# A change to a kernel

A Trainium2 kernel in raw Bass. Each change is traced through the code before it is run; then its result is given, and at the end why.

## The inputs

The reference program's inputs, by name, type and shape:

~~~text
L0_attn_x: float32 [8, 512, 128]
L0_attn_w_qkv: float32 [384, 128]
L0_attn_w_out: float32 [128, 128]
L0_ffn_ln1_g: float32 [128]
L0_ffn_ln1_b: float32 [128]
L0_ffn_ln2_g: float32 [128]
L0_ffn_ln2_b: float32 [128]
L0_ffn_w_qkv: float32 [128, 384]
L0_ffn_w_o: float32 [128, 128]
L0_ffn_w_gate: float32 [128, 8]
L0_ffn_w1: float32 [8, 128, 512]
L0_ffn_b1: float32 [8, 512]
L0_ffn_w2: float32 [8, 512, 128]
L0_ffn_b2: float32 [8, 128]
~~~

## The kernel

This version passes the check below. Parts that the changes do not touch are left out, as marked.

~~~python
from contextlib import ExitStack
import numpy as np
import concourse.bass as bass
from concourse import mybir
F32 = mybir.dt.float32
BF16 = mybir.dt.bfloat16
U32 = mybir.dt.uint32
I32 = mybir.dt.int32
ALU = mybir.AluOpType
ACT = mybir.ActivationFunctionType
AX_X = mybir.AxisListType.X
P = 128
B, T, C = 8, 512, 128
NT = T // P
H, HD = 16, 8
SCALE = float(HD) ** -0.5
EPS = 1e-5
E, F = 8, 512
FT = F // P
TOP = 2
NEG = -3e38
N = B * T
WEIGHT, PLACE = C, C + 1
ROW = C + 2
CHOICES = TOP * NT
BLK = 2 * P
BLT = BLK // P
BLOCKS = TOP * N // BLK + E
SEG = N + BLK
SEG_BLOCKS = N // BLK
SPARE = BLOCKS - TOP * N // BLK
TABLE_ROWS = E * SEG + SPARE * BLK
DEPTH = 8
W_DEPTH = 4
PACK_W1, PACK_W2, PACK_B1, PACK_B2 = 0, F, F + FT * C, F + FT * C + FT
PACK = PACK_B2 + C
LOCAL, CAUSAL = 0, 1
UNITS = 2 * B
GROUP = 4
GROUPS = H // GROUP
VW = 16
QUAD = 32
PARTS = 3
Q_SLOTS = (slice(0, 3), slice(3, 6, 2), slice(4, 5))
K_SLOTS = (slice(2, 5), slice(0, 6, 5), slice(1, 2))
SLOTS = 7
STACK_ROWS = SLOTS * HD
SHIFT_ROWS = tuple(d * SLOTS + SLOTS - 1 for d in range(2))
CHUNKS = {
# ... lines 50 to 52 left out
STEPS = {layer: GROUPS * len(CHUNKS[layer]) for layer in CHUNKS}
RING = 2 * GROUP
def max_banks(layer):
    out = []
    for g in range(GROUPS):
        for i in range(NT):
            first = max(0, i - 1) * P if layer == LOCAL else 0
            keys = (i + 1) * P - first
            heads = T // keys
            out += [(i, h, heads, first, keys) for h in range(g * GROUP, (g + 1) * GROUP, heads)]
    return out
BANKS = {layer: max_banks(layer) for layer in (LOCAL, CAUSAL)}
JOBS = {
    LOCAL: {0: ("v",), 1: ("xt",), 2: ("qk",), 3: ("t0", "t1"), 4: ("t2", "t3"), 5: ("on",), 6: ("shift", "out")},
    CAUSAL: {0: ("v",), 2: ("xt",), 3: ("qk",), 4: ("t0", "t1"), 5: ("t2", "t3"), 6: ("on",), 7: ("out",), 9: ("xf", "shift"),
             10: ("route",), 11: ("rank",)},
}
MAX_STEPS = {LOCAL: range(0, 6), CAUSAL: range(0, 9)}
SEGMENTS = [(-2, 0), (-1, 0), (0, 0), (1, 0), (2, 2), (6, 0), (7, 0), (8, 0), (9, 0), (10, 2), (14, 0), (15, 0), (16, 0)]
def floor0(n):
    return max(0, n) if isinstance(n, int) else n
class Iteration:
    def __init__(self, pair, rep):
        self.pair, self.parity, self.rep = pair, rep % 2, rep
        self.layer_now = self.layer(0)
        self.steps = STEPS[self.layer_now]
    def exists(self, off):
        return 0 <= self.rep + off < UNITS
    def layer(self, off):
        return LOCAL if self.rep + off < B else CAUSAL
    def unit(self, off):
        return self.pair * 2 + (self.parity + off)
    def batch(self, off):
        return self.unit(off) - (0 if self.layer(off) == LOCAL else B)
    def slot(self, off):
        return (self.parity + off) % 2
    def same_parity_before(self, off):
        return self.pair + (self.parity + off) // 2
    def before(self, off, local, causal):
        if self.layer(off) == LOCAL:
            return self.unit(off) * local
        return self.batch(off) * causal + B * local
    def jobs(self, step):
        return JOBS[self.layer_now].get(step, ())
    def banks_at(self, step):
        if not self.exists(1) or step not in MAX_STEPS[self.layer_now]:
            return range(0)
        n, steps = len(BANKS[self.layer(1)]), MAX_STEPS[self.layer_now]
        k = step - steps[0]
        return range(n * k // len(steps), n * (k + 1) // len(steps))
def build(nc, x, w_qkv1, w_out1, g1, b1, g2, b2, w_qkv2, w_o2, w_gate, w1, bias1, w2, bias2, out):
    ctx = ExitStack()
    with ctx:
        def sb(name, shape, dt=F32):
            return ctx.enter_context(nc.sbuf_tensor(name, shape, dt))
        def sem(name):
            return ctx.enter_context(nc.semaphore(name))
        tokens = sb("tokens", [P, B, NT, C])
        resid = sb("resid", [P, B, NT, C])
        pack = sb("pack", [P, E, PACK])
# ... lines 113 to 122 left out
        parts = [sb(f"parts_{s}", [P, PARTS, T], BF16) for s in "qk"]
        rest = [sb(f"rest_{s}", [P, T]) for s in "qk"]
# ... lines 125 to 133 left out
        o_norm = sb("o_norm", [P, NT, C])
# ... lines 135 to 174 left out
        wq1_raw, wo1_raw, bias1_raw = raw[:, 0:3, :], raw[:, 3, :], rest[1][0:E * FT, 0:C]
        hidden = probs
        def words(stack):
            return stack[:, :, :].rearrange("p h t -> p (h t)").bitcast(F32)
# ... lines 179 to 183 left out
        def bank(name):
            return ctx.enter_context(nc.psum_tensor(name, [P, T], F32))
# ... lines 186 to 188 left out
        misc = [bank(f"misc{i}") for i in range(2)]
        hidden_ps = score_ps + max_ps
        y_ps = o_ps
        scratch = nc.dram_tensor("parts_dram", (2, 2, H, STACK_ROWS, T), BF16, kind="Internal").ap()
        table = nc.dram_tensor("rows_dram", (TABLE_ROWS, ROW), F32, kind="Internal").ap()
        outputs = nc.dram_tensor("outputs_dram", (TOP * N, C), F32, kind="Internal").ap()
        attn_w = sem("attn_w")
        moe_w = sem("moe_w")
        tokens_in = sem("tokens_in")
        consts = sem("consts")
        zeroed = sem("zeroed")
        va_cleared = sem("va_cleared")
        pool_zeroed = sem("pool_zeroed")
# ... lines 202 to 206 left out
        h_ready = sem("h_ready")
        xt_ps, xt_sb = sem("xt_ps"), sem("xt_sb")
        q_ps, k_ps = sem("q_ps"), sem("k_ps")
        part0 = [sem(f"part0_{s}") for s in "qk"]
        rest_ready = [sem(f"rest_{s}_ready") for s in "qk"]
        part1 = [sem(f"part1_{s}") for s in "qk"]
        part2 = [sem(f"part2_{s}") for s in "qk"]
        stored = [sem(f"stored_{s}") for s in "qk"]
# ... lines 215 to 226 left out
        ont_ps, ont_sb = sem("ont_ps"), sem("ont_sb")
        proj_ps, y_ready = sem("proj_ps"), sem("y_ready")
        LN = {}
# ... lines 230 to 232 left out
        sum_ready = sem("sum_ready")
# ... lines 234 to 250 left out
        block_ps, biased, block_done = sem("block_ps"), sem("biased"), sem("block_done")
        y_out = [sem(f"y_out{i}") for i in range(DEPTH)]
        y_in = sem("y_in")
        pair_sum, final_sum = sem("pair_sum"), sem("final_sum")
        result_ready, result_out = sem("result_ready"), sem("result_out")
        ROUTE = ("vals", "idx", "idf", "eq0", "eq1", "sum", "w0")
        PLACING = ("at", "next", "own", "sum", "rows")
        PAIRS = FT // 2
        ATTN_LOADS = 16 * 10
        HALVES = 2
        MOE_LOADS = 16 * (2 + E)
        STEPS_ALL = B * (STEPS[LOCAL] + STEPS[CAUSAL])
        CHUNKS_ALL = GROUP * STEPS_ALL
        BANKS_ALL = B * (len(BANKS[LOCAL]) + len(BANKS[CAUSAL]))
        def chunks_before(it, off):
            return it.before(off, GROUP * STEPS[LOCAL], GROUP * STEPS[CAUSAL])
        def steps_before(it, off):
            return it.before(off, STEPS[LOCAL], STEPS[CAUSAL])
        def banks_before(it, off):
            return it.before(off, len(BANKS[LOCAL]), len(BANKS[CAUSAL]))
        dve_stands, pool_stands, sp_stands = sem("dve_stands"), sem("pool_stands"), sem("sp_stands")
        def run(eng, iteration):
            for first, pairs in SEGMENTS:
                if not pairs:
                    iteration(Iteration(first // 2, first))
                    continue
                with eng.Fori(first // 2, first // 2 + pairs) as pair:
                    iteration(Iteration(pair, first))
                    iteration(Iteration(pair, first + 1))
        def loads(turn, like, off, depth=DEPTH):
            return turn * (DEPTH // depth) + ((like % DEPTH - off) // depth + 1)
        def run_blocks(eng, stage):
            for n in range(DEPTH):
                stage(n, n, 0)
            with eng.Fori(1, BLOCKS // DEPTH) as turn:
                for i in range(DEPTH):
                    stage(turn * DEPTH + i, DEPTH + i, turn)
            for n in range(BLOCKS, BLOCKS + 2):
                stage(n, n, n // DEPTH)
        def run_rows(eng, row):
            row(0, (0, 1))
            with eng.Fori(1, B // HALVES - 1) as b:
                row(b, (0, b + 1))
            with eng.Fori(B // HALVES - 1, B - 1) as b:
                row(b, (1, b + 1))
            row(B - 1, None)
        block = ctx.enter_context(nc.Block())
        @block.sync
        def _(sp):
            def by_slot(p, side):
                return scratch[p, side].rearrange("h (d s) t -> (h d) s t", s=SLOTS)
            def load_tokens(it, off):
                p = it.slot(off)
                sp.wait_ge(xt_ps, floor0(it.unit(off - 1)))
                sp.dma_start(h_in[p][:, :, :], x[it.batch(off)].rearrange("(t p) c -> p t c", p=P)).then_inc(h_loaded[p], 16)
            def store_parts(it, off):
                p = it.slot(off)
                for side, slots in ((0, Q_SLOTS), (1, K_SLOTS)):
                    sp.wait_ge(part2[side], it.unit(off + 1))
                    for g in range(GROUPS):
                        sp.wait_ge(qk_loaded[p][g], floor0(it.same_parity_before(off) * 32))
                    sp.sem_inc(sp_stands, 1)
                    for part in range(PARTS):
                        place = by_slot(p, side)[:, slots[part], :]
                        sp.dma_start(place, parts[side][:, part, :].unsqueeze(1).to_broadcast(place.shape)).then_inc(stored[side], 16)
            def load_group(it, off, g):
                p = it.slot(off)
                for side in range(2):
                    sp.wait_ge(stored[side], it.unit(off + 1) * (16 * PARTS))
                sp.sem_inc(sp_stands, 1)
                if it.exists(off - 2):
                    types = len(CHUNKS[it.layer(off - 2)])
                    sp.wait_ge(scores_ready, chunks_before(it, off - 2) + (g + 1) * types * GROUP)
                    sp.sem_inc(sp_stands, 1)
                heads = slice(g * GROUP, (g + 1) * GROUP)
                for side, stack in ((0, q_st[p]), (1, k_st[p])):
                    sp.dma_start(stack[0:STACK_ROWS, heads, :], scratch[p, side, heads].rearrange("h r t -> r h t")).then_inc(qk_loaded[p][g], 16)
            def write_shift(it, off):
                p = it.slot(off)
                sp.wait_ge(lo_ready, it.unit(off + 1))
                for g in range(GROUPS):
                    sp.wait_ge(qk_loaded[p][g], (it.same_parity_before(off) + 1) * 32)
                for row, shift in zip(SHIFT_ROWS, (shift_hi, shift_lo)):
                    sp.dma_start(q_st[p][row:row + 1, :, :], shift[:, :]).then_inc(shift_in[p], 16)
            def iteration(it):
                if it.exists(2) and it.layer(2) == LOCAL:
                    load_tokens(it, 2)
                if it.exists(0) and it.layer(0) == LOCAL:
                    e = it.unit(0)
                    sp.dma_start(pack[:, e, PACK_W2:PACK_B1].rearrange("p (f c) -> p f c", c=C),
                                 w2[e].rearrange("(f p) c -> p f c", p=P)).then_inc(moe_w, 16)
                    share = table.rearrange("(n p r) c -> n p r c", n=B, p=P)
                    sp.dma_start(share[it.unit(0)], spare_row.unsqueeze(1).to_broadcast([P, TABLE_ROWS // (B * P), ROW])
                                 ).then_inc(spared, 16)
                if it.exists(2):
                    store_parts(it, 2)
                    for g in range(GROUPS - 1):
                        load_group(it, 2, g)
                if it.exists(1):
                    write_shift(it, 1)
                if it.exists(2):
                    load_group(it, 2, GROUPS - 1)
            sp.wait_ge(consts, 1)
            for p in range(2):
                for side, constant in ((0, zeros_b), (1, ones_b)):
                    sp.dma_start(by_slot(p, side)[:, SLOTS - 1, :], constant).then_inc(shift_rows, 16)
            sp.wait_ge(shift_rows, 64)
            sp.wait_ge(zeroed, 2)
            sp.wait_ge(pool_zeroed, 2)
            sp.wait_ge(consts, 4)
            run(sp, iteration)
            sp.wait_ge(setup_sb, 1)
            sp.wait_ge(moe_w, MOE_LOADS)
            sp.wait_ge(scores_ready, CHUNKS_ALL)
            sp.wait_ge(planned, 1)
            sp.wait_ge(rows_out, B * CHOICES * 16)
            def stage(n, like, turn):
                if like >= BLOCKS:
                    return
                i, w = like % DEPTH, like % W_DEPTH
                if like >= DEPTH:
                    sp.wait_ge(y_out[i], turn * (BLT * 16))
                    sp.sem_inc(sp_stands, 1)
                first = nc.values_load(block_row[0:1, bass.ds(n, 1)], engines=[mybir.EngineType.SP], min_val=0,
                                       max_val=TABLE_ROWS - BLK)
                sp.dma_start(block_x[i], table[bass.ds(first, BLK), :].rearrange("(t p) c -> p t c", p=P)).then_inc(x_in[i], 16)
                if like >= W_DEPTH:
                    sp.wait_ge(block_done, n - (W_DEPTH - 1))
                    sp.sem_inc(sp_stands, 1)
                expert = nc.values_load(block_expert[0:1, bass.ds(n, 1)], engines=[mybir.EngineType.SP], min_val=0, max_val=E - 1)
                sp.dma_start(block_w[w], pack[:, bass.ds(expert, 1), :].rearrange("p e w -> p (e w)")).then_inc(w_in[w], 16)
            run_blocks(sp, stage)
            for done in y_out:
# ... lines 384 to 392 left out
        def _(pool):
# ... lines 394 to 415 left out
            nc.gpsimd.memset(tri_b[:, :], 1.0)
            nc.gpsimd.memset(not_after[:, :, :], 1.0).then_inc(consts, 1)
            nc.gpsimd.iota(next_row[:, :], pattern=[[SEG, E]], base=0, channel_multiplier=0, allow_small_or_imprecise_dtypes=True)
            nc.gpsimd.iota(block_from[:, :, :], pattern=[[SEG, E], [BLK, SEG_BLOCKS]], base=0, channel_multiplier=0,
# ... lines 420 to 422 left out
            nc.gpsimd.iota(places[:, :, :, :], pattern=[[T, B], [N, TOP], [P, NT]], base=0, channel_multiplier=1)
            pool.wait_ge(consts, 5)
            nc.gpsimd.affine_select(out=tri_b[:, :], in_=tri_b[:, :], compare_op=ALU.is_ge, fill=0.0, base=-1,
                                    pattern=[[1, P]], channel_multiplier=-1)
            nc.gpsimd.affine_select(out=not_after[:, :, :], in_=not_after[:, :, :], compare_op=ALU.is_ge, fill=0.0, base=0,
                                    pattern=[[1, E], [-1, E]], channel_multiplier=0).then_inc(consts, 1)
            def send(b, j):
                if j == 0:
                    pool.wait_ge(placing, (b + 1) * len(PLACING))
                    pool.wait_ge(rows_copied, b + 1)
                    pool.wait_ge(rows_ready, b + 1)
                    pool.wait_ge(spared, B * 16)
                    pool.sem_inc(pool_stands, 1)
                nc.gpsimd.indirect_dma_start(out=table[:, :], out_offset=bass.IndirectOffsetOnAxis(ap=row_at[:, j:j + 1], axis=0),
                                             in_=rows[:, j // NT, j % NT, :], in_offset=None, bounds_check=TABLE_ROWS - 1,
                                             oob_is_err=False).then_inc(rows_out, 16)
            def root(kind, n):
                pool.wait_ge(LN[kind][2], n + 1)
                _, _, var_eps, rstd = norm_sb[kind]
                nc.gpsimd.tensor_tensor(rstd[:, :], var_eps[:, :], neg_half[:, :], ALU.pow).then_inc(LN[kind][3], 1)
            def iteration(it):
                types = len(CHUNKS[it.layer_now])
                for k in range(it.steps):
                    def roots():
                        if k == (0 if it.layer_now == LOCAL else 1) and it.exists(2) and it.layer(2) == CAUSAL:
                            root("h", it.batch(2))
                        if "out" in it.jobs(k - 1) and it.exists(-1):
                            root("x1" if it.layer(-1) == LOCAL else "moe", it.batch(-1))
                    if not it.exists(0):
                        roots()
                    if it.exists(0):
                        chunk = CHUNKS[it.layer_now][k % types]
                        own = [col for _, _, _, col in chunk]
                        ahead = [col + P for _, _, n, col in chunk if it.layer_now == LOCAL and n > P]
                        for c in range(GROUP):
                            n = k * GROUP + c
                            if c == 2:
                                roots()
                            pool.wait_ge(exp_done, chunks_before(it, 0) + n + 1)
                            pool.sem_inc(pool_stands, 1)
                            for columns, sign in ((own, 1), (ahead, -1)):
                                if not columns:
                                    continue
                                step = columns[-1] - columns[0] or P
                                view = probs[:, n % RING, columns[0]:columns[-1] + P]
                                if len(columns) > 1:
                                    view = probs[:, n % RING, :].rearrange("p (n q) -> p n q", q=P)[
                                        :, columns[0] // P:columns[-1] // P + 1:step // P, :]
                                    pattern = [[0, len(columns)], [sign, P]]
                                else:
                                    pattern = [[sign, P]]
                                last = nc.gpsimd.affine_select(out=view, in_=view, compare_op=ALU.is_ge, fill=0.0, base=0,
                                                               pattern=pattern, channel_multiplier=-sign)
                            last.then_inc(masked, 1)
                    if "qk" in it.jobs(k - 1) and it.exists(2):
                        for side in range(2):
                            pool.wait_ge(part1[side], it.unit(3))
                            nc.gpsimd.tensor_tensor(parts[side][:, 2, :], rest[side][:, :], parts[side][:, 1, :],
                                                    ALU.subtract).then_inc(part2[side], 1)
                    if it.exists(-2) and it.layer(-2) == CAUSAL and k < NT:
                        for r in range(TOP):
                            send(it.batch(-2), k * TOP + r)
# ... lines 485 to 487 left out
            def stage(m, like, turn):
                if like < 2:
                    return
                n, i = m - 2, like % 2
                pool.wait_ge(block_done, n + 1)
                pool.sem_inc(pool_stands, 1)
                for t in range(BLT):
                    place = block_x[(like - 2) % DEPTH][:, t, PLACE:ROW].bitcast(U32)
                    nc.gpsimd.indirect_dma_start(out=outputs[:, :], out_offset=bass.IndirectOffsetOnAxis(ap=place, axis=0),
                                                 in_=block_y[i][:, t, :], in_offset=None, bounds_check=TOP * N - 1,
                                                 oob_is_err=False).then_inc(y_out[(like - 2) % DEPTH], 16)
            run_blocks(pool, stage)
            def both(half, b):
                pool.wait_ge(y_in, (half + 1) * 32)
                nc.gpsimd.tensor_tensor(tokens[:, b, :, :], tokens[:, b, :, :], second[:, b, :, :], ALU.add).then_inc(pair_sum, 1)
            def row(b, then):
                if then:
                    both(*then)
                root("final", b)
            both(0, 0)
            run_rows(pool, row)
        @block.scalar
        def _(act):
            act.dma_start(wq1_raw, w_qkv1.rearrange("(s o) c -> o s c", o=P)).then_inc(attn_w, 16)
            act.dma_start(wo1_raw, w_out1).then_inc(attn_w, 16)
            act.dma_start(bias1_raw, bias1.rearrange("e (f p) -> (e f) p", p=P)).then_inc(attn_w, 16)
            act.dma_start(wq_sb[1][:, :], w_qkv2).then_inc(attn_w, 16)
            act.dma_start(wo_sb[1][:, :], w_o2).then_inc(attn_w, 16)
            act.dma_start(wg_sb[:, :], w_gate).then_inc(attn_w, 16)
            for i, v in enumerate((g1, b1, g2, b2)):
                act.dma_start(norms[:, i:i + 1], v.unsqueeze(1)).then_inc(attn_w, 16)
            act.dma_start(tokens[:, :, :, :].rearrange("p b t c -> p (b t) c"),
                          x.rearrange("b (t p) c -> p (b t) c", p=P)).then_inc(tokens_in, 16)
            act.wait_ge(setup_ps, 2)
            nc.scalar.activation(wq_sb[0][:, :], misc[0][:, 0:3 * C], ACT.Copy)
            nc.scalar.activation(wo_sb[0][:, :], misc[1][:, 0:C], ACT.Copy)
            nc.scalar.activation(pack[:, :, PACK_B1:PACK_B2], misc[1][:, C:C + E * FT].rearrange("p (e f) -> p e f", f=FT),
                                 ACT.Copy).then_inc(setup_sb, 1)
            act.dma_start(pack[:, :, PACK_W1:PACK_W2], w1.rearrange("e d f -> d e f")).then_inc(moe_w, 16)
            act.dma_start(pack[:, :, PACK_B2:PACK], bias2.unsqueeze(0).to_broadcast([P, E, C])).then_inc(moe_w, 16)
            def copy_o(it, off, g):
                types = len(CHUNKS[it.layer(off)])
                act.wait_ge(pv_done, steps_before(it, off) + (g + 1) * types)
                act.wait_ge(ot_ps, floor0(it.unit(off - 1) * NT))
                nc.scalar.activation(o_t[it.slot(off)][:, g, :], o_ps[g % 2][:, :], ACT.Copy).then_inc(o_copied, 1)
            def take(it, k):
# ... lines 534 to 538 left out
                if "on" in it.jobs(k) and it.exists(-1):
                    act.wait_ge(ont_ps, it.unit(0))
                    act.wait_ge(proj_ps, floor0(it.unit(-1)))
                    if it.exists(-2) and it.layer(-2) == CAUSAL:
                        act.wait_ge(logits_ps, it.batch(-1))
                    nc.scalar.activation(o_norm_t[:, :], misc[0][:, :], ACT.Copy).then_inc(ont_sb, 1)
                if "xt" in it.jobs(k) and it.exists(2):
# ... lines 546 to 561 left out
                if it.exists(-1) and it.layer(-1) == CAUSAL:
                    if "xf" in it.jobs(k):
                        act.wait_ge(xf_ps, it.batch(0))
                        act.wait_ge(proj_ps, it.unit(0))
                        nc.scalar.activation(moe_in_t[:, :], misc[1][:, :], ACT.Identity, scale=norms[:, 2:3],
# ... lines 567 to 573 left out
            def iteration(it):
                types = len(CHUNKS[it.layer_now])
                for k in range(it.steps):
                    if not it.exists(0):
                        take(it, k)
                    if it.exists(0):
                        width = sum(n for _, _, n, _ in CHUNKS[it.layer_now][k % types])
                        for c in range(GROUP):
                            n = k * GROUP + c
                            if c == 2:
                                take(it, k)
                            act.wait_ge(scores_ready, chunks_before(it, 0) + n + 1)
                            act.wait_ge(pv_done, floor0(steps_before(it, 0) + (k - 1)))
                            nc.scalar.activation(probs[:, n % RING, 0:width], score_ps[n % 2][:, 0:width], ACT.Exp,
                                                 scale=SCALE).then_inc(exp_done, 1)
# ... lines 589 to 591 left out
            def stage(m, like, turn):
                if 1 <= like <= BLOCKS:
                    n, i, w = m - 1, (like - 1) % 2, (like - 1) % W_DEPTH
                    if like >= 3:
                        act.wait_ge(block_ps, n - 1)
                    for f in range(FT):
                        if f % 2 == 0:
                            act.wait_ge(hidden_filled, n * PAIRS + (f // 2 + 1))
                        nc.scalar.activation(hidden[:, i * FT + f, 0:BLK], hidden_ps[2 * i + f // 2][:, f % 2 * BLK:(f % 2 + 1) * BLK],
                                             ACT.Gelu_apprx_tanh, bias=block_w[w][:, PACK_B1 + f:PACK_B1 + f + 1]).then_inc(hidden_ready, 1)
                if like < BLOCKS:
                    act.wait_ge(bx_ps, m + 1)
                    if like >= 2:
                        act.wait_ge(hidden_filled, (m - 1) * PAIRS)
                    nc.scalar.activation(block_xt[like % 2], misc[like % 2][:, 0:BLK], ACT.Identity, scale=norms[:, 2:3],
                                         bias=norms[:, 3:4]).then_inc(bx_sb, 1)
            run_blocks(act, stage)
            def row(b, then):
                act.wait_ge(result_ready, b + 1)
                act.dma_start(out[b].rearrange("(t p) c -> p t c", p=P), tokens[:, b, :, :]).then_inc(result_out, 16)
            run_rows(act, row)
        @block.vector
        def _(dve):
# ... lines 615 to 621 left out
            def norm_stats(kind, n, source, ready):
                stats_done, mean_done, var_done, _ = LN[kind]
                stats, mean_var, var_eps, _ = norm_sb[kind]
                dve.wait_ge(ready, n)
                for t in range(NT):
                    last = nc.vector.bn_stats(stats[:, t, :], source[:, t, :])
                last.then_inc(stats_done, 1)
                dve.wait_ge(stats_done, n + 1)
                dve.sem_inc(dve_stands, 1)
                for t in range(NT):
                    last = nc.vector.bn_aggr(mean_var[:, t, :], stats[:, t, :])
                last.then_inc(mean_done, 1)
                dve.wait_ge(mean_done, n + 1)
                nc.vector.tensor_scalar(var_eps[:, :], mean_var[:, :, 1], EPS, None, ALU.add).then_inc(var_done, 1)
            def norm_apply(kind, n, source, target, ready):
                _, mean_var, _, rstd = norm_sb[kind]
                dve.wait_ge(LN[kind][3], n + 1)
                for t in range(NT):
                    last = nc.vector.tensor_scalar(target[:, t, :], source[:, t, :], mean_var[:, t, 0:1], rstd[:, t:t + 1],
                                                   ALU.subtract, ALU.mult)
                last.then_inc(ready, 1)
            def divide(it, t):
# ... lines 644 to 646 left out
                dve.wait_ge(ot_ps, n + 1)
                nc.vector.reciprocal(inv_sum[:, :].unsqueeze(2), o_view[:, :, HD:HD + 1]).then_inc(inv_ready, 1)
                dve.wait_ge(inv_ready, n + 1)
                dve.wait_ge(ont_ps, floor0(it.unit(-1)))
                if it.exists(-2):
                    if it.layer(-2) == LOCAL:
                        dve.wait_ge(x1_ready, it.batch(-1) if it.layer(-1) == LOCAL else B)
                    else:
                        dve.wait_ge(moe_in_ready, it.batch(-1))
                nc.vector.tensor_tensor(o_norm[:, t, :].rearrange("p (h d) -> p h d", d=HD), o_view[:, :, 0:HD],
                                        inv_sum[:, :].unsqueeze(2).to_broadcast([P, H, HD]), ALU.mult).then_inc(on_ready, 1)
            def finish(it):
                dve.wait_ge(proj_ps, it.unit(0))
                b = it.batch(-1)
                proj = misc[1][:, :].rearrange("p (t c) -> p t c", c=C)
                if it.layer(-1) == LOCAL:
                    dve.wait_ge(tokens_in, 16)
                    dve.wait_ge(x1_ready, b)
                    nc.vector.tensor_tensor(y[:, :, :], proj, tokens[:, b, :, :], ALU.add).then_inc(y_ready, 1)
                    dve.wait_ge(y_ready, it.unit(0))
                    norm_stats("x1", b, y, x1_ready)
                else:
                    dve.wait_ge(x1_ready, B)
                    dve.wait_ge(moe_in_ready, b)
                    dve.wait_ge(sum_ready, b)
                    nc.vector.tensor_tensor(y[:, :, :], proj, resid[:, b, :, :], ALU.add).then_inc(y_ready, 1)
                    dve.wait_ge(y_ready, it.unit(0))
                    dve.wait_ge(h_ready, b + 1)
                    nc.vector.tensor_tensor(resid[:, b, :, :], y[:, :, :], resid[:, b, :, :], ALU.add).then_inc(sum_ready, 1)
                    norm_stats("moe", b, y, moe_in_ready)
            def finish_norm(it):
                b = it.batch(-1)
                if it.layer(-1) == LOCAL:
                    norm_apply("x1", b, y, resid[:, b, :, :], x1_ready)
                else:
                    dve.wait_ge(xf_ps, floor0(b))
                    dve.wait_ge(rows_out, floor0(b * (CHOICES * 16)))
                    dve.wait_ge(spared, B * 16)
                    norm_apply("moe", b, y, rows[:, 0, :, 0:C], moe_in_ready)
            def route(it):
                b = it.batch(-1)
                done = {name: b * len(ROUTE) + (i + 1) for i, name in enumerate(ROUTE)}
                dve.wait_ge(routed, b * len(ROUTE))
                dve.wait_ge(logits_ps, b + 1)
                nc.vector.tensor_copy(logits[:, :, :].rearrange("p t e -> p (t e)"), misc[1][:, 0:NT * E]).then_inc(logits_sb, 1)
# ... lines 692 to 705 left out
                dve.wait_ge(ranked, b)
                dve.wait_ge(placing, b * len(PLACING))
                for r in range(TOP):
                    nc.vector.tensor_tensor(chosen[:, r * NT:(r + 1) * NT, :], expert_ids[:, :, :],
                                            top_idf[:, :, r:r + 1].to_broadcast([P, NT, E]), ALU.is_equal).then_inc(routed, 1)
            def place(it):
                b = it.batch(-1)
# ... lines 713 to 726 left out
            def weigh(it):
                b = it.batch(-1)
                done = {name: b * len(ROUTE) + (i + 1) for i, name in enumerate(ROUTE)}
                weight = [rows[:, r, :, WEIGHT:WEIGHT + 1].rearrange("p t c -> p (t c)") for r in range(TOP)]
                dve.wait_ge(gap_exped, b + 1)
                nc.vector.tensor_scalar(gap_sum[:, :], gap_exp[:, :], 1.0, None, ALU.add).then_inc(routed, 1)
                dve.wait_ge(routed, done["sum"])
                nc.vector.reciprocal(weight[0], gap_sum[:, :]).then_inc(routed, 1)
                for r in range(TOP):
                    nc.vector.tensor_copy(rows[:, r, :, PLACE:ROW].bitcast(U32).rearrange("p t c -> p (t c)"), places[:, b, r, :])
                dve.wait_ge(routed, done["w0"])
                nc.vector.tensor_tensor(weight[1], gap_exp[:, :], weight[0], ALU.mult).then_inc(rows_ready, 1)
            def norm_input(it, k):
                if it.exists(2) and it.layer(2) == CAUSAL:
                    b = it.batch(2)
                    if k == 0:
                        dve.wait_ge(x1_ready, b + 1)
                        norm_stats("h", b, resid[:, b, :, :], h_ready)
                    if k == 1:
                        dve.wait_ge(xt_ps, it.unit(1))
                        norm_apply("h", b, resid[:, b, :, :], h_in[it.slot(2)], h_ready)
# ... lines 748 to 784 left out
            def iteration(it):
                for k in range(it.steps):
                    if it.layer_now == LOCAL:
                        norm_input(it, k)
                    for n in it.banks_at(k):
                        i, h, heads, _, keys = BANKS[it.layer(1)][n]
                        p = it.slot(1)
                        dve.wait_ge(max_filled, banks_before(it, 1) + (n + 1))
                        dve.wait_ge(maxt_ps, floor0(it.unit(0)))
                        nc.vector.tensor_reduce(row_max[p][:, i, h:h + heads],
                                                max_ps[n % 2][:, :][:, 0:heads * keys].rearrange("p (h k) -> p h k", k=keys),
                                                AX_X, ALU.max).then_inc(max_taken, 1)
                    if it.layer_now == CAUSAL:
                        norm_input(it, k)
                    take(it, k)
            run(dve, iteration)
            def plan():
                PLAN = ("used", "blocks", "end_terms", "end", "skip", "past", "expert", "limited", "past_rows", "rows", "first")
                done = {name: i + 1 for i, name in enumerate(PLAN)}
                blocks = [P, BLOCKS, E]
                dve.wait_ge(placing, B * len(PLACING))
                for side in range(2):
                    dve.wait_ge(part2[side], UNITS)
                nc.vector.tensor_tensor(block_used, next_row[:, :].unsqueeze(2).to_broadcast([P, E, SEG_BLOCKS]),
                                        block_from[:, :, :], ALU.is_gt).then_inc(planning, 1)
                dve.wait_ge(planning, done["used"])
                nc.vector.tensor_reduce(blocks_of[:, :], block_used, AX_X, ALU.add).then_inc(planning, 1)
                dve.wait_ge(planning, done["blocks"])
                nc.vector.tensor_tensor(end_terms, blocks_of[:, :].unsqueeze(1).to_broadcast([P, E, E]), not_after[:, :, :],
                                        ALU.mult).then_inc(planning, 1)
                dve.wait_ge(planning, done["end_terms"])
                nc.vector.tensor_reduce(end_block[:, :], end_terms, AX_X, ALU.add).then_inc(planning, 1)
                nc.vector.tensor_scalar(skip_rows[:, :], blocks_of[:, :], -float(BLK), float(SEG), ALU.mult, ALU.add).then_inc(planning, 1)
                dve.wait_ge(planning, done["skip"])
                nc.vector.tensor_tensor(past, block_no[:, :].unsqueeze(2).to_broadcast(blocks),
                                        end_block[:, :].unsqueeze(1).to_broadcast(blocks), ALU.is_ge).then_inc(planning, 1)
                dve.wait_ge(planning, done["past"])
                nc.vector.tensor_reduce(block_f[:, 0, :], past, AX_X, ALU.add).then_inc(planning, 1)
                dve.wait_ge(planning, done["expert"])
                nc.vector.tensor_scalar(block_expert, block_f[:, 0, :], float(E - 1), None, ALU.min).then_inc(planning, 1)
                nc.vector.tensor_tensor(past, past, skip_rows[:, :].unsqueeze(1).to_broadcast(blocks),
                                        ALU.mult).then_inc(planning, 1)
                dve.wait_ge(planning, done["past_rows"])
                nc.vector.tensor_reduce(block_f[:, 1, :], past, AX_X, ALU.add).then_inc(planning, 1)
                dve.wait_ge(planning, done["rows"])
                nc.vector.scalar_tensor_tensor(out=block_row, in0=block_no[:, :], scalar=float(BLK), in1=block_f[:, 1, :],
                                               op0=ALU.mult, op1=ALU.add).then_inc(planned, 1)
            plan()
            dve.wait_ge(ont_ps, UNITS)
            def stage(m, like, turn):
                if like < 2:
                    return
                n, i, d, w = m - 2, like % 2, (like - 2) % DEPTH, (like - 2) % W_DEPTH
                dve.wait_ge(block_ps, n + 1)
                if like >= 4:
                    dve.wait_ge(y_out[(like - 4) % DEPTH], loads(turn, like, 4) * (BLT * 16))
                nc.vector.tensor_tensor(block_y[i], y_ps[i][:, 0:BLK].rearrange("p (t c) -> p t c", c=C),
                                        block_w[w][:, PACK_B2:PACK].unsqueeze(1).to_broadcast([P, BLT, C]), ALU.add).then_inc(biased, 1)
                dve.wait_ge(biased, n + 1)
                for t in range(BLT):
                    last = nc.vector.tensor_scalar(block_y[i][:, t, :], block_y[i][:, t, :], block_x[d][:, t, WEIGHT:WEIGHT + 1], None,
                                                   ALU.mult)
                last.then_inc(block_done, 1)
            run_blocks(dve, stage)
            def add(b):
                dve.wait_ge(pair_sum, b + 1)
                nc.vector.tensor_tensor(resid[:, b, :, :], resid[:, b, :, :], tokens[:, b, :, :], ALU.add).then_inc(final_sum, 1)
            def row(b, then):
                dve.wait_ge(final_sum, b + 1)
                norm_stats("final", b, resid[:, b, :, :], result_ready)
                if then:
                    add(then[1])
                norm_apply("final", b, resid[:, b, :, :], tokens[:, b, :, :], result_ready)
            dve.wait_ge(sum_ready, B)
            add(0)
            run_rows(dve, row)
        @block.tensor
        def _(pe):
            pe.wait_ge(consts, 3)
            pe.wait_ge(attn_w, ATTN_LOADS)
            for s in range(3):
                last = nc.tensor.transpose(misc[0][:, s * C:(s + 1) * C], wq1_raw[:, s, :], ident[:, :])
            last.then_inc(setup_ps, 1)
            nc.tensor.transpose(misc[1][:, 0:C], wo1_raw, ident[:, :])
            nc.tensor.transpose(misc[1][:, C:C + E * FT], bias1_raw, ident[0:E * FT, 0:E * FT]).then_inc(setup_ps, 1)
            pe.wait_ge(zeroed, 2)
            for o in o_ps:
                last = nc.tensor.matmul(o[:, :], q_st[0][:, 0, 0:P], q_st[0][:, 0, :], start=True, stop=True)
            last.then_inc(o_cleared, 1)
            pe.wait_ge(setup_sb, 1)
            def score_chunk(it, k, c):
                n = k * GROUP + c
                types = len(CHUNKS[it.layer_now])
                h = (k // types) * GROUP + c
                p = it.slot(0)
                if n == 0:
                    pe.wait_ge(shift_in[p], (it.same_parity_before(0) + 1) * 32)
                pe.wait_ge(exp_done, floor0(chunks_before(it, 0) + (n - 1)))
                for j, q0, width, col in CHUNKS[it.layer_now][k % types]:
                    last = nc.tensor.matmul(score_ps[n % 2][:, col:col + width], k_st[p][:, h, j * P:(j + 1) * P],
                                            q_st[p][:, h, q0:q0 + width], start=True, stop=True)
                last.then_inc(scores_ready, 1)
# ... lines 887 to 902 left out
            def max_bank(it, n):
                layer = it.layer(1)
                i, h0, heads, first, keys = BANKS[layer][n]
                p = it.slot(1)
                if i == 0 and first == 0 and h0 % GROUP == 0:
                    pe.wait_ge(qk_loaded[p][h0 // GROUP], (it.same_parity_before(1) + 1) * 32)
                pe.wait_ge(max_taken, floor0(banks_before(it, 1) + (n - 1)))
                for m in range(heads):
                    nc.tensor.matmul(max_ps[n % 2][:, m * keys:(m + 1) * keys], q_st[p][:, h0 + m, i * P:(i + 1) * P],
                                     k_st[p][:, h0 + m, first:first + keys], start=True, stop=False)
                    tiles = 2 if layer == LOCAL and i > 0 else 1
                    last = nc.tensor.matmul(max_ps[n % 2][:, (m + 1) * keys - tiles * P:(m + 1) * keys], ident_b[:, :],
                                            mask_b[:, 2 - tiles:2, :].rearrange("p n k -> p (n k)"), start=False, stop=True)
                last.then_inc(max_filled, 1)
            def side_jobs(it, k):
# ... lines 918 to 979 left out
                if it.exists(-1) and it.layer(-1) == CAUSAL:
                    if "xf" in jobs:
                        pe.wait_ge(moe_in_ready, it.batch(0))
                        for t in range(NT):
                            last = nc.tensor.transpose(misc[1][:, t * P:(t + 1) * P], rows[:, 0, t, 0:C], ident[:, :])
                        last.then_inc(xf_ps, 1)
                    if "route" in jobs:
                        pe.wait_ge(xf_sb, it.batch(0))
                        for t in range(NT):
                            last = nc.tensor.matmul(misc[1][:, t * E:(t + 1) * E], moe_in_t[:, t * P:(t + 1) * P], wg_sb[:, :],
                                                    start=True, stop=True)
                        last.then_inc(logits_ps, 1)
                    if "rank" in jobs:
                        pe.wait_ge(routed, it.batch(-1) * len(ROUTE) + 5)
                        width = CHOICES + 1
                        for d in range(width):
# ... lines 996 to 1007 left out
                    last.then_inc(maxt_ps, 1)
            def iteration(it):
                for k in range(it.steps):
                    banks = it.banks_at(k)
                    each = -(-len(banks) * 2 // 5)
                    first = (0, each, 2 * each, len(banks), len(banks))
                    def maxima(part):
                        for n in banks[min(len(banks), first[part]):min(len(banks), first[part + 1])]:
                            max_bank(it, n)
                    for c in range(GROUP):
                        if it.exists(0):
                            score_chunk(it, k, c)
                        if c == 0:
                            side_jobs(it, k)
                        maxima(c)
                        if c == 2:
                            if k == 0 and it.exists(-1):
                                times_v(it, -1, STEPS[it.layer(-1)] - 1)
                            elif k > 0 and it.exists(0):
                                times_v(it, 0, k - 1)
            run(pe, iteration)
            pe.wait_ge(exp_done, CHUNKS_ALL)
            pe.wait_ge(max_taken, BANKS_ALL)
            pe.wait_ge(o_copied, UNITS * GROUPS)
            pe.wait_ge(ont_sb, UNITS)
            pe.wait_ge(placing, B * len(PLACING))
            def stage(m, like, turn):
                if 1 <= like <= BLOCKS:
                    n, i, w = m - 1, (like - 1) % 2, (like - 1) % W_DEPTH
                    pe.wait_ge(w_in[w], loads(turn, like, 1, W_DEPTH) * 16)
                    pe.wait_ge(bx_sb, n + 1)
                    if like >= 3:
                        pe.wait_ge(hidden_ready, (n - 1) * FT)
                    for f in range(FT):
                        last = nc.tensor.matmul(hidden_ps[2 * i + f // 2][:, f % 2 * BLK:(f % 2 + 1) * BLK],
                                                block_w[w][:, PACK_W1 + f * P:PACK_W1 + (f + 1) * P], block_xt[i],
                                                start=True, stop=True)
                        if f % 2 == 1:
                            last.then_inc(hidden_filled, 1)
                if like < BLOCKS:
                    pe.wait_ge(x_in[like % DEPTH], loads(turn, like, 0) * 16)
                    if like >= 2:
                        pe.wait_ge(bx_sb, m - 1)
                    for t in range(BLT):
                        last = nc.tensor.transpose(misc[like % 2][:, t * P:(t + 1) * P], block_x[like % DEPTH][:, t, 0:C], ident[:, :])
                    last.then_inc(bx_ps, 1)
                if like >= 2:
                    n, i, w = m - 2, like % 2, (like - 2) % W_DEPTH
                    pe.wait_ge(hidden_ready, (n + 1) * FT)
                    if like >= 4:
                        pe.wait_ge(biased, n - 1)
                    for t in range(BLT):
                        for f in range(FT):
                            last = nc.tensor.matmul(y_ps[i][:, t * C:(t + 1) * C], hidden[:, i * FT + f, t * P:(t + 1) * P],
                                                    block_w[w][:, PACK_W2 + f * C:PACK_W2 + (f + 1) * C],
                                                    start=(f == 0), stop=(f == FT - 1))
                    last.then_inc(block_ps, 1)
            run_blocks(pe, stage)
INPUTS = ["L0_attn_x", "L0_attn_w_qkv", "L0_attn_w_out", "L0_ffn_ln1_g", "L0_ffn_ln1_b", "L0_ffn_ln2_g", "L0_ffn_ln2_b",
          "L0_ffn_w_qkv", "L0_ffn_w_o", "L0_ffn_w_gate", "L0_ffn_w1", "L0_ffn_b1", "L0_ffn_w2", "L0_ffn_b2"]
def kernel(**inputs):
# ... lines 1069 to 1072 left out
    for name in INPUTS:
        a = np.ascontiguousarray(inputs[name])
        arrays[f"in_{name}"] = a
        args.append(nc.dram_tensor(f"in_{name}", a.shape, mybir.dt.from_np(a.dtype), kind="ExternalInput").ap())
    args.append(nc.dram_tensor("out_x", (B, T, C), F32, kind="ExternalOutput").ap())
# ... lines 1078 to 1081 left out
~~~

## The check

Each version is built for the chip and then run in the instruction-level simulator with its race detector on. The run must end, and the outputs must be finite and agree with the reference within bounds. A version can fail by a data race, a semaphore race, a deadlock, NaN or inf, wrong values, a read of memory that it has not written, or a refusal by the build. The simulator fills memory that was never written with NaN and refuses most reads of bytes that still belong to an earlier tile. The race detector takes semaphore waits and drains, with what follows from them, as order. Queue order serves between TensorE's matmuls and transposes, except in the row-tile case below; on another engine it does not order a compute instruction's write after an earlier compute instruction's read, whatever the distance. It also counts as data races, when nothing orders them, two engines on one PSUM bank and 32-partition quadrant, reads included; two matmuls from different row tiles of one tiling mode into one bank and quadrant; and two Pool instructions in which different Q7 cores both read or both write the same 16 partitions, the cores being counted from each operand's start partition. A wait on an engine's compute instruction covers its earlier compute instructions. Most reads of SBUF or PSUM bytes last written under another tensor's name are refused, padding included.

## Change 1, to the kernel above

~~~diff
--- before.py
+++ after.py
@@ -64,10 +64,9 @@
 BANKS = {layer: max_banks(layer) for layer in (LOCAL, CAUSAL)}
 JOBS = {
     LOCAL: {0: ("v",), 1: ("xt",), 2: ("qk",), 3: ("t0", "t1"), 4: ("t2", "t3"), 5: ("on",), 6: ("shift", "out")},
-    CAUSAL: {0: ("v",), 2: ("xt",), 3: ("qk",), 4: ("t0", "t1"), 5: ("t2", "t3"), 6: ("on",), 7: ("out",), 9: ("xf", "shift"),
-             10: ("route",), 11: ("rank",)},
+    CAUSAL: {0: ("v",), 2: ("xt",), 3: ("qk",), 4: ("t0", "t1"), 5: ("t2", "t3"), 6: ("on",), 7: ("out",), 9: ("xf",), 10: ("shift", "route"), 11: ("rank",)},
 }
-MAX_STEPS = {LOCAL: range(0, 6), CAUSAL: range(0, 9)}
+MAX_STEPS = {LOCAL: range(0, 6), CAUSAL: range(0, 10)}
 SEGMENTS = [(-2, 0), (-1, 0), (0, 0), (1, 0), (2, 2), (6, 0), (7, 0), (8, 0), (9, 0), (10, 2), (14, 0), (15, 0), (16, 0)]
 def floor0(n):
     return max(0, n) if isinstance(n, int) else n
@@ -192,6 +191,7 @@
         scratch = nc.dram_tensor("parts_dram", (2, 2, H, STACK_ROWS, T), BF16, kind="Internal").ap()
         table = nc.dram_tensor("rows_dram", (TABLE_ROWS, ROW), F32, kind="Internal").ap()
         outputs = nc.dram_tensor("outputs_dram", (TOP * N, C), F32, kind="Internal").ap()
+        raw_w = sem("raw_w")
         attn_w = sem("attn_w")
         moe_w = sem("moe_w")
         tokens_in = sem("tokens_in")
@@ -256,9 +256,10 @@
         ROUTE = ("vals", "idx", "idf", "eq0", "eq1", "sum", "w0")
         PLACING = ("at", "next", "own", "sum", "rows")
         PAIRS = FT // 2
-        ATTN_LOADS = 16 * 10
+        RAW_LOADS = 16 * 3
+        ATTN_LOADS = 16 * 7
         HALVES = 2
-        MOE_LOADS = 16 * (2 + E)
+        MOE_LOADS = 16 * (1 + 2 * E)
         STEPS_ALL = B * (STEPS[LOCAL] + STEPS[CAUSAL])
         CHUNKS_ALL = GROUP * STEPS_ALL
         BANKS_ALL = B * (len(BANKS[LOCAL]) + len(BANKS[CAUSAL]))
@@ -333,10 +334,15 @@
                 for row, shift in zip(SHIFT_ROWS, (shift_hi, shift_lo)):
                     sp.dma_start(q_st[p][row:row + 1, :, :], shift[:, :]).then_inc(shift_in[p], 16)
             def iteration(it):
-                if it.exists(2) and it.layer(2) == LOCAL:
+                if it.exists(2) and it.layer(2) == LOCAL and it.rep >= 0:
                     load_tokens(it, 2)
+                if it.rep == 0:
+                    sp.dma_start(tokens[:, :, :, :].rearrange("p b t c -> p (b t) c"),
+                                 x.rearrange("b (t p) c -> p (b t) c", p=P)).then_inc(tokens_in, 16)
+                    sp.dma_start(pack[:, :, PACK_B2:PACK], bias2.unsqueeze(0).to_broadcast([P, E, C])).then_inc(moe_w, 16)
                 if it.exists(0) and it.layer(0) == LOCAL:
                     e = it.unit(0)
+                    sp.dma_start(pack[:, e, PACK_W1:PACK_W2], w1[e]).then_inc(moe_w, 16)
                     sp.dma_start(pack[:, e, PACK_W2:PACK_B1].rearrange("p (f c) -> p f c", c=C),
                                  w2[e].rearrange("(f p) c -> p f c", p=P)).then_inc(moe_w, 16)
                     share = table.rearrange("(n p r) c -> n p r c", n=B, p=P)
@@ -350,6 +356,8 @@
                     write_shift(it, 1)
                 if it.exists(2):
                     load_group(it, 2, GROUPS - 1)
+            for first in range(2):
+                load_tokens(Iteration(first // 2 - 1, first - 2), 2)
             sp.wait_ge(consts, 1)
             for p in range(2):
                 for side, constant in ((0, zeros_b), (1, ones_b)):
@@ -448,6 +456,11 @@
                             root("h", it.batch(2))
                         if "out" in it.jobs(k - 1) and it.exists(-1):
                             root("x1" if it.layer(-1) == LOCAL else "moe", it.batch(-1))
+                            if it.layer(-1) == CAUSAL:
+                                b = it.batch(-1)
+                                pool.wait_ge(h_ready, b + 1)
+                                pool.sem_inc(pool_stands, 1)
+                                nc.gpsimd.tensor_tensor(resid[:, b, :, :], y[:, :, :], resid[:, b, :, :], ALU.add).then_inc(sum_ready, 1)
                     if not it.exists(0):
                         roots()
                     if it.exists(0):
@@ -508,23 +521,19 @@
             run_rows(pool, row)
         @block.scalar
         def _(act):
-            act.dma_start(wq1_raw, w_qkv1.rearrange("(s o) c -> o s c", o=P)).then_inc(attn_w, 16)
-            act.dma_start(wo1_raw, w_out1).then_inc(attn_w, 16)
-            act.dma_start(bias1_raw, bias1.rearrange("e (f p) -> (e f) p", p=P)).then_inc(attn_w, 16)
+            act.dma_start(wq1_raw, w_qkv1.rearrange("(s o) c -> o s c", o=P)).then_inc(raw_w, 16)
+            act.dma_start(wo1_raw, w_out1).then_inc(raw_w, 16)
+            act.dma_start(bias1_raw, bias1.rearrange("e (f p) -> (e f) p", p=P)).then_inc(raw_w, 16)
             act.dma_start(wq_sb[1][:, :], w_qkv2).then_inc(attn_w, 16)
             act.dma_start(wo_sb[1][:, :], w_o2).then_inc(attn_w, 16)
             act.dma_start(wg_sb[:, :], w_gate).then_inc(attn_w, 16)
             for i, v in enumerate((g1, b1, g2, b2)):
                 act.dma_start(norms[:, i:i + 1], v.unsqueeze(1)).then_inc(attn_w, 16)
-            act.dma_start(tokens[:, :, :, :].rearrange("p b t c -> p (b t) c"),
-                          x.rearrange("b (t p) c -> p (b t) c", p=P)).then_inc(tokens_in, 16)
             act.wait_ge(setup_ps, 2)
             nc.scalar.activation(wq_sb[0][:, :], misc[0][:, 0:3 * C], ACT.Copy)
             nc.scalar.activation(wo_sb[0][:, :], misc[1][:, 0:C], ACT.Copy)
             nc.scalar.activation(pack[:, :, PACK_B1:PACK_B2], misc[1][:, C:C + E * FT].rearrange("p (e f) -> p e f", f=FT),
                                  ACT.Copy).then_inc(setup_sb, 1)
-            act.dma_start(pack[:, :, PACK_W1:PACK_W2], w1.rearrange("e d f -> d e f")).then_inc(moe_w, 16)
-            act.dma_start(pack[:, :, PACK_B2:PACK], bias2.unsqueeze(0).to_broadcast([P, E, C])).then_inc(moe_w, 16)
             def copy_o(it, off, g):
                 types = len(CHUNKS[it.layer(off)])
                 act.wait_ge(pv_done, steps_before(it, off) + (g + 1) * types)
@@ -671,8 +680,6 @@
                     dve.wait_ge(sum_ready, b)
                     nc.vector.tensor_tensor(y[:, :, :], proj, resid[:, b, :, :], ALU.add).then_inc(y_ready, 1)
                     dve.wait_ge(y_ready, it.unit(0))
-                    dve.wait_ge(h_ready, b + 1)
-                    nc.vector.tensor_tensor(resid[:, b, :, :], y[:, :, :], resid[:, b, :, :], ALU.add).then_inc(sum_ready, 1)
                     norm_stats("moe", b, y, moe_in_ready)
             def finish_norm(it):
                 b = it.batch(-1)
@@ -861,7 +868,7 @@
         @block.tensor
         def _(pe):
             pe.wait_ge(consts, 3)
-            pe.wait_ge(attn_w, ATTN_LOADS)
+            pe.wait_ge(raw_w, RAW_LOADS)
             for s in range(3):
                 last = nc.tensor.transpose(misc[0][:, s * C:(s + 1) * C], wq1_raw[:, s, :], ident[:, :])
             last.then_inc(setup_ps, 1)
@@ -872,6 +879,7 @@
                 last = nc.tensor.matmul(o[:, :], q_st[0][:, 0, 0:P], q_st[0][:, 0, :], start=True, stop=True)
             last.then_inc(o_cleared, 1)
             pe.wait_ge(setup_sb, 1)
+            pe.wait_ge(attn_w, ATTN_LOADS)
             def score_chunk(it, k, c):
                 n = k * GROUP + c
                 types = len(CHUNKS[it.layer_now])
@@ -1011,6 +1019,8 @@
                     banks = it.banks_at(k)
                     each = -(-len(banks) * 2 // 5)
                     first = (0, each, 2 * each, len(banks), len(banks))
+                    if it.layer_now == CAUSAL:
+                        first = [(len(banks) * part + 3) // 4 for part in range(5)]
                     def maxima(part):
                         for n in banks[min(len(banks), first[part]):min(len(banks), first[part + 1])]:
                             max_bank(it, n)
~~~

### Trace

**Step 1. Hunks.**
- JOBS/MAX_STEPS: CAUSAL "shift" moves from step 9 to 10; causal maxima use 10 steps.
- New semaphore `raw_w`; constants become RAW_LOADS 48, ATTN_LOADS 112, MOE_LOADS 16·17 = 272.
- SP: the first two `load_tokens` precede its waits; `tokens`, `bias2` and per-expert `w1` loads move to SP.
- Pool: `resid += y` with `sum_ready` is added in `roots`; DVE loses that add and its `h_ready` wait.
- ACT: three raw loads use `raw_w`; three later loads leave.
- PE: waits `raw_w` first and `attn_w` after `setup_sb`; causal maxima spread over four parts.

**Step 2. Bank counts.** Causal banks per group: i=0 gives 1, i=1 gives 2, i=2 and i=3 give 4 each, so 11, and 44 in all. `range(n*k//10, n*(k+1)//10)` gives 0..3 at k=0, 17..21 at k=4 and 39..43 at k=9. PE and DVE both use `banks_at`, so fills and reductions match. For 4 banks `first` is 0,1,2,3,4; for 5 banks 0,2,3,4,5; for none, all 0. Every bank is issued once, in order.

**Step 3. Can part 3 close a wait cycle?** It now follows `times_v` at c=2 and `score_chunk` at c=3, while DVE holds `take(it, k)` until all banks of k are reduced. Score chunk c=3 waits `exp_done` for c=1 of step k; ACT runs c=1 before its `take` at c=2. That exp waits `pv_done` for products through k-2. The product for k-1 consumes masked chunks of k-1, and Pool's roots there follow statistics of "out" at k-2, or "h" at DVE step 0 for Pool step 1. All of those DVE parts come before DVE step k. Chunk c=0 of k+1 does need ACT's take at k, but PE has by then issued all banks of k. The body of `times_v` is left out; its printed placement shows no need for DVE's step k.

**Step 4. Shift at step 10.** Bank 43 is filled in PE step 9 and DVE reduces it before its step 10, so the maxima transposes have what they need. `write_shift` waits `lo_ready >= unit+1`, then PE's next-unit chunk 0 waits `shift_in`. SP reaches `write_shift` after `load_group` g=2, which waits 36 chunks (end of step 8), while g=3 with its 48 chunks comes after. No wait in SP points back at step 10.

**Step 5. Shift beside route: one PSUM bank?** Route writes `misc[1][:, t*E:(t+1)*E]`. In the passing version shift shared a step with xf, which writes `misc[1]`, and in LOCAL it shares one with "out", whose result is also read from `misc[1]`. The shift transposes and rank's output bank are in unprinted lines of `side_jobs` and `take`. The printed rank wait is `routed ... + 5`, a DVE increment from step 10. Whether the shift's readers precede it cannot be seen; this remains an open risk, not a finding.

**Step 6. Pool's new add, inputs.** For b=0 (rep 9, k=8): `root("moe", b)` has waited var_done >= 1. DVE reaches that only after `y_ready`, through statistics of y, so y is written and DVE's read of `resid[:, b]` in the y add has finished. The "h" normalisation also read `resid[:, b]`; `pool.wait_ge(h_ready, b + 1)` covers it, since `norm_apply` increments once per batch. Float32 SBUF operands of `tensor_tensor` are legal on Pool, and every operand starts at partition 0, so each Q7 core stays on its own partitions.

**Step 7. Pool's new add, later users.** Next finish (b=1) waits `sum_ready >= 1` before overwriting y; a middle one, b=4, waits 4. Its `moe_in_ready` wait covers DVE's own earlier y reads. The last add is b=7 at rep 16, k=8: `exists(0)` is false there, but `roots()` runs through the other branch. `sum_ready` ends at 8 and `dve.wait_ge(sum_ready, B)` guards `add(0)`. Only Pool increments it in printed code now. The removed `h_ready` wait protected only the moved write; `x1_ready >= B` still orders the read of resid in the y add.

**Step 8. Does Pool's add stall anything in a ring?** Its `h_ready` value was reached when that unit was two iterations ahead. The masks of c=2 and 3 come later but need no DVE result that waits for this add. No cycle.

**Step 9. Raw and attention loads.** `raw_w` receives wq1, wo1 and bias1 = 48, waited before the PE transposes read them. `attn_w` receives wq2, wo2, gate and four norms = 7·16 = 112. Does ACT touch `norms` before 112? The setup activations read only misc. Its later scaled copies wait on PE results issued after `pe.wait_ge(attn_w, ATTN_LOADS)`, for example `xf_ps` or `bx_ps`, so the order follows through PE.

**Step 10. Early token loads.** `Iteration(-1, -2)` has slot(2)=0, batch 0, wait value floor0(-1)=0; `Iteration(-1, -1)` has parity 1, slot(2)=1, batch 1, wait value 0. These equal the iterations `run` builds for -2 and -1, and `it.rep >= 0` skips duplicates there. At rep 0 batch 2 waits `xt_ps >= 1`, so slot 0 has been consumed. The load no longer follows `zeroed`, `pool_zeroed` and `consts`. Printed waits tie `zeroed` to the stacks; unprinted setup lines could touch `h_in`, but a buffer wholly overwritten by its load needs no clearing.

**Step 11. Moved tokens and expert loads.** Rep 0 occurs once in SEGMENTS, outside any Fori. `tokens_in` reaches 16 and finish waits 16 before reading. W1 loads run for e=0..7, each [128,512] to columns 0..511 of one expert, disjoint from ACT's B1 write. Total 1 + 8 + 8 = 17 completions = 272, waited before any `block_w` load. Waiting for the full total avoids the partial-count trap of DMA semaphores that the Trainium skill's DMA page describes.

**Step 12. Weighing.** No printed line yields a fault. The riskiest new access is Pool's read of y and in-place write of resid, closed by `root`'s var_done wait, `h_ready >= b+1`, and finish's `sum_ready >= b`. The residual risk is a PSUM ordering of shift against rank in unprinted lines, which would be a data race. The forecast is that the version passes.

Verdict before the run: it passes the check (chance of passing: 80 in 100).

### Result

The version failed with a data race.

~~~text
RaceCondition: Single-core race (core 0)
WRITE(o_norm) without proper synchronization with prior op READ(o_norm) which is Pool instruction #1046, but this WRITE is only synchronized with Pool instructions through #1045.
Prior Instruction I-3851 :  PL TensorTensor out=[dt.float32@resid_set+3584:[[4096, 128], [1, 512]]] in=[dt.float32@o_norm_set:[[512, 128], [1, 512]], dt.float32@resid_set+3584:[[4096, 128], [1, 512]]] op=AluOpType.add  update:S[sum_ready]++1
Current Instruction I-9817 : DVE TensorTensor wait:S[block_ps]>=1 out=[dt.float32@o_norm_set:[[512, 128], [1, 256]]] in=[dt.float32@o_ps0_set:[[512, 128], [1, 256]], dt.float32@k_st0_set+1028:[[4096, 128], [0, 2], [1, 128]]] op=AluOpType.add  update:S[biased]++1
~~~

## Trying a fix

The message pairs Pool's new `resid += y` with DVE's first block bias add. Its prior instruction reads `o_norm_set` as `y` and updates `resid_set+3584`; 3584 = 7·NT·C, so this is the last batch, b=7. The current instruction writes 256 elements of `o_norm_set`: `block_y[0]` of block 0, waiting `block_ps>=1`. DVE is ordered only through Pool #1045, while the add is #1046. Moving the add out of `finish` left no following finish to wait for the eighth `sum_ready`; `dve.wait_ge(sum_ready, B)` stands after `run_blocks(dve, stage)`. DVE must wait for all eight adds before its first `block_y` write. One wait before the blocks serves both buffers. Earlier `divide` writes need none: `ot_ps` follows products of chunks Pool masked after its add.

~~~diff
--- before.py
+++ after.py
@@ -839,4 +839,5 @@
             plan()
             dve.wait_ge(ont_ps, UNITS)
+            dve.wait_ge(sum_ready, B)
             def stage(m, like, turn):
                 if like < 2:
~~~

Pool's eighth `sum_ready` increment completes with its read of `y`, so every later `block_y` write follows it. Batches 0 to 7 give exactly B increments, and the last add needs only DVE's finish and an older `h_ready`, both before this wait, so no cycle arises. The later wait for the same count stays harmless. No space is added. The remaining risk is another fault in the block phase or in left-out overlays, which the first one hid. Chance of passing: 88 in 100.

The patched version passed the check.

The run confirms that the eighth-count wait orders the last add before the block writes; the patched version was not run on a chip. It cures the fault. The old wait before `add(0)` is now redundant. That `divide` needs none rests on left-out lines. "needs only DVE's finish and an older `h_ready`" is false: earlier Pool `send` waits precede it too.

## Why change 1 failed

The deciding rule, that a DVE write needs a wait covering Pool's read, comes from the message and the check. Before the change DVE made the read itself, and its later wait on `stats_done` covered that earlier instruction.

On a chip the engines are likewise ordered only by semaphores, but planning, sends and loads lie between the two. Actual overlap is unclear and not run.

The trace in hindsight. Step 7 went wrong. It took the next finish as what overwrites `y`, and accepted that "`dve.wait_ge(sum_ready, B)` guards `add(0)`" was enough for the last add. It assumed `y` had bytes of its own and did not list writers under other names.

The printed code hints at the sharing. `divide` waits `x1_ready` or `moe_in_ready`, counts that cover readers of `y`, just before it writes `o_norm`. `dve.wait_ge(ont_ps, UNITS)`, which likely covers PE's reads of `o_norm`, stands before the stages that write `block_y`.

Step 12 repeated the error by calling the new read closed by `root`, `h_ready` and finish's wait. The first two order what precedes the add, and finish's wait has no trip after the last batch. Its residual worry, shift against rank, is not what the message reports, and the patched version keeps shift at step 10. The bank counts of step 2 and the load totals of steps 9 and 11 recount correctly.

To carry over. When a read moves to another engine, list every later writer of those bytes, aliases included, and find for each a wait or a drain, or an order that follows from one, that covers the new reader, above all after the last loop trip. An unexplained wait before a write is a clue to shared memory.
